# A change to a kernel

A Trainium2 kernel in raw Bass. Each change is traced through the code before it is run; then its result is given, and at the end why.

## The inputs

From the reference program:

~~~python
kernel_name = 'mk_lm_tower_d1_tok_ids256_r4_1782e4'
~~~

The reference program's inputs, by name, type and shape:

~~~text
x: int32 [64, 200]
L0_tok_item_emb: float32 [50001, 64]
L0_tok_pos_emb: float32 [200, 64]
L0_tok_ln0_w: float32 [64]
L0_tok_ln0_b: float32 [64]
L0_tok_cw: float32 [2, 101, 64, 2]
L0_tok_fln_w: float32 [2, 64]
L0_tok_fln_b: float32 [2, 64]
L0_tok_d1_w: float32 [2, 64, 256]
L0_tok_d1_b: float32 [2, 256]
L0_tok_d2_w: float32 [2, 256, 64]
L0_tok_d2_b: float32 [2, 64]
L0_tok_iln_w: float32 [2, 64]
L0_tok_iln_b: float32 [2, 64]
L0_attn_Wq: float32 [64, 512]
L0_attn_Wk: float32 [64, 512]
L0_attn_Wv: float32 [64, 512]
L0_attn_Wo: float32 [512, 64]
L0_ffn_Wr: float32 [64, 8]
L0_ffn_br: float32 [8]
L0_ffn_ln_g: float32 [8, 64]
L0_ffn_ln_b: float32 [8, 64]
L0_ffn_W1: float32 [8, 64, 256]
L0_ffn_b1: float32 [8, 256]
L0_ffn_W2: float32 [8, 256, 64]
L0_ffn_b2: float32 [8, 64]
~~~

## The kernel

This version passes the check below. Parts that the changes do not touch are left out, as marked.

~~~python
from contextlib import ExitStack
import concourse.bass as bass
from concourse import mybir
F32 = mybir.dt.float32
F16 = mybir.dt.float16
I32 = mybir.dt.int32
ALU = mybir.AluOpType
ACT = mybir.ActivationFunctionType
AX_X = mybir.AxisListType.X
RMAX = bass.bass_isa.ReduceOp.max
BATCH = 64
SEQ = 200
HID = 64
DFF = 256
HEADS = 8
# ... lines 16 to 20 left out
TILES = 2 * BATCH
GT = 8
GROUPS = TILES // GT
NC = GT // 2 * S
PT_ = 4
PAIRS = BATCH // 2
AHEAD = 2
# ... lines 28 to 34 left out
def need(eng, sem, value):
    if not (isinstance(value, int) and value <= 0):
        eng.wait_ge(sem, value)
def late(g):
    return not isinstance(g, int) or g >= 2
def first(g):
    return isinstance(g, int) and g == 0
def pipelined(eng, count, unroll, stages):
# ... lines 43 to 48 left out
    def one(step, phase):
        for stage, k in stages:
            if isinstance(step, int) and not 0 <= step - k < count:
                continue
            stage(step - k, (phase - k) % unroll)
    for step in range(start):
        one(step, step % unroll)
# ... lines 56 to 60 left out
    for step in range(start + rounds * unroll, count + lag):
        one(step, step % unroll)
def build(nc, x, emb, pos, ln0_w, ln0_b, cw, fln_w, fln_b, d1_w, d1_b, d2_w, d2_b, iln_w, iln_b,
# ... lines 64 to 67 left out
    def sem(name):
        if name not in names:
            names[name] = ctx.enter_context(nc.semaphore(name))
        return names[name]
# ... lines 72 to 76 left out
    with ctx:
# ... lines 78 to 91 left out
        AS = sb(ctx, "AS", [P, HEADS, HID], F16)
        BS = sb(ctx, "BS", [P, HEADS, HID], F16)
# ... lines 94 to 103 left out
        with ExitStack() as st:
# ... lines 105 to 113 left out
            WX = sb(st, "WX", [HID, 3, HEADS * HID])
            WXT = sb(st, "WXT", [HID, 3, HEADS, 2, HID])
            WO = sb(st, "WO", [HID, HEADS, HID])
            AN = sb(st, "AN", [P, HEADS, HID])
            BN = sb(st, "BN", [P, HEADS, HID])
# ... lines 119 to 126 left out
            TP = pb(st, "TP", [HID, 3, HEADS, HID])
            AP_ = pb(st, "AP_", [P, HEADS, HID])
            BP_ = pb(st, "BP_", [P, HEADS, HID])
# ... lines 130 to 137 left out
            def _(sp):
                small = sem("small_loads")
                n = 0
                with nc.allow_non_contiguous_dma(reason="small parameters"):
                    sp.dma_start(IDX[:], x.rearrange("b (u s) -> s (b u)", u=2)).then_inc(sem("ids_loaded"), 16)
                    todo = [
# ... lines 144 to 152 left out
                        (WO[:], wo.rearrange("(m h) d -> m h d", h=HEADS)),
# ... lines 154 to 193 left out
            def _(pool):
# ... lines 195 to 202 left out
                for g in range(GROUPS):
                    pool.wait_ge(sem(f"gathered{g}"), 16 * GT)
            @block.scalar
            def _(act):
# ... lines 207 to 210 left out
                for g in range(GROUPS):
# ... lines 212 to 214 left out
            def _(pe):
# ... lines 216 to 220 left out
                for i in range(3):
                    for h in range(HEADS):
                        last = nc.tensor.transpose(TP[:, i, h, :], WX[:, i, h::HEADS], EYE[0:HID, 0:HID])
                last.then_inc(sem("wx_transposed"), 1)
                pe.wait_ge(sem("wxt_ready"), 6)
                for h in range(HEADS):
                    last = nc.tensor.matmul(AP_[:, h, :], WXT[:, 0, h, :, :], WXT[:, 1, h, 0, :], start=True, stop=True)
                last.then_inc(sem("a_done"), 1)
                for h in range(HEADS):
# ... lines 230 to 237 left out
            def _(dve):
# ... lines 239 to 247 left out
                for l in range(LAYERS):
                    dve.wait_ge(sem("kernel_summed"), l + 1)
                    link(nc.vector.tensor_copy(KERN[:, l, :], KP[:, l, 0:LAGS]))
                    link(nc.vector.tensor_scalar(KERN[:, l, S - 1:S], KERN[:, l, S - 1:S], 1.0, None, ALU.add))
                    nc.vector.tensor_scalar(KERN[:, l, :], KERN[:, l, :], GAIN[:, l:l + 1], None,
                                            ALU.mult).then_inc(sem("kernel_ready"), 1)
                    link(nc.vector.tensor_scalar(CBIAS[:, l, :], CW0[:, l, :, 0], 1.0, None, ALU.add))
# ... lines 255 to 258 left out
                nc.vector.tensor_tensor(B1S[:], B1S[:], B1P[:], ALU.add)
# ... lines 260 to 283 left out
                def centre(g, b):
# ... lines 285 to 287 left out
                    nc.vector.tensor_tensor(xv, xv, POS[:].unsqueeze(1).broadcast_to([S, GT // 2, 2, HID]),
                                            ALU.add).then_inc(sem("pos_added"), 1)
# ... lines 290 to 292 left out
                    nc.vector.scalar_tensor_tensor(CEN[b][:], SUM[b][:].unsqueeze(2).broadcast_to([S, GT, HID]),
                                                   -1.0 / HID, xg, ALU.mult, ALU.add).then_inc(sem("n_cen"), 1)
                def scale(g, b):
# ... lines 296 to 303 left out
                    link(v.tensor_scalar(SS[:], SS[:], EPS_TOK, None, ALU.add))
                    link(v.tensor_scalar(RS[:].bitcast(I32), SS[:].bitcast(I32), -0.5, float(0x5F3759DF), ALU.mult, ALU.add))
                    for _ in range(4):
                        link(v.tensor_tensor(RT[:], RS[:], RS[:], ALU.mult))
                        link(v.scalar_tensor_tensor(RT[:], RT[:], -0.5, SS[:], ALU.mult, ALU.mult))
                        link(v.scalar_tensor_tensor(RS[:], RT[:], 1.5, RS[:], ALU.add, ALU.mult))
                    v.tensor_tensor(X[0:S, g * GT:(g + 1) * GT, :], CEN[b][:],
                                    RS[:].unsqueeze(2).broadcast_to([S, GT, HID]), ALU.mult)
                for g in range(GROUPS + 1):
                    if g < GROUPS:
# ... lines 314 to 317 left out
        for l in range(LAYERS):
            with ExitStack() as lay:
                with ExitStack() as st:
# ... lines 321 to 326 left out
                    def _(sp):
                        def load(g, b):
                            need(sp, sem("conv_mm"), cb + g - NT + 1 if not isinstance(g, int) or g >= NT else 0)
# ... lines 330 to 351 left out
                    def _(dve):
                        def store(g, b):
                            dve.wait_ge(sem("conv_mm"), cb + g + 1)
                            nc.vector.tensor_tensor(
                                Z[0:S, :, g * CH:(g + 1) * CH].rearrange("s t c -> s c t"), YP[b][:],
                                CBIAS[:, l, g * CH:(g + 1) * CH].unsqueeze(2).broadcast_to([S, CH, TILES]),
                                ALU.add).then_inc(sem("conv_out"), 1)
                        for g in range(CSTEPS):
                            store(g, g % NT)
                with ExitStack() as st:
# ... lines 362 to 375 left out
                    gb = l * GROUPS
                    last_layer = l == LAYERS - 1
                    count = AHEAD if last_layer else GROUPS
                    @block.vector
                    def _(dve):
                        def centre(k, src, g, b):
                            nc.vector.reduce_sum(SUM[b][:, k, :], src, AX_X).then_inc(sem(f"f_sum{k}"), 1)
                            dve.wait_ge(sem(f"f_sum{k}"), gb + g + 1)
                            nc.vector.scalar_tensor_tensor(
                                CEN[b][:, k], SUM[b][:, k, :].unsqueeze(2).broadcast_to([S, GT, HID]),
                                -1.0 / HID, src, ALU.mult, ALU.add).then_inc(sem(f"f_cen{k}"), 1)
# ... lines 387 to 397 left out
                        def residual(g, b):
# ... lines 399 to 402 left out
                            nc.vector.scalar_tensor_tensor(R[b][:], PY[b][:, 0:NC], D2B[:, l:l + 1], XT[b][:], ALU.add,
                                                           ALU.add).then_inc(sem("f_r"), 1)
# ... lines 405 to 407 left out
                        def scale_out(g, b):
# ... lines 409 to 417 left out
                            nc.vector.tensor_tensor(xg, HB[b][:], LASTB[:].unsqueeze(1).broadcast_to([S, GT, HID]),
                                                    ALU.add)
# ... lines 420 to 424 left out
                    def _(act):
                        def square(k, g, b):
                            act.wait_ge(sem(f"f_cen{k}"), gb + g + 1)
                            nc.scalar.activation(SQ[b][:, k], CEN[b][:, k], ACT.Square, scale=HID ** -0.5).then_inc(sem(f"f_sq{k}"), 1)
                        def affine(g, b):
                            act.wait_ge(sem("f_xt"), gb + g + 1)
                            if late(g):
                                act.wait_ge(sem("f_r"), gb + g - 1)
                            nc.scalar.activation(XT[b][:], PT[:, 0:NC], ACT.Identity, bias=FB[:, l:l + 1],
                                                 scale=FW[:, l:l + 1]).then_inc(sem("f_xt_sb"), 1)
# ... lines 435 to 442 left out
                        pipelined(act, count, 2, [(lambda g, b: square(0, g, b), 0), (affine, 1),
                                                   (gelu, 1), (lambda g, b: square(1, g, b), 2)])
                    @block.gpsimd
                    def _(pool):
                        def rstd(k, g, b):
                            pool.wait_ge(sem(f"f_ss{k}"), gb + g + 1)
                            nc.gpsimd.tensor_tensor(RS[b][:, k, :], SS[b][:, k, :], EPS_T[0:S, :], ALU.add).then_inc(sem(f"f_var{k}"), 1)
                            pool.wait_ge(sem(f"f_var{k}"), gb + g + 1)
                            nc.gpsimd.tensor_tensor(RS[b][:, k, :], RS[b][:, k, :], NHALF[0:S, 0:GT],
                                                    ALU.pow).then_inc(sem(f"f_rs{k}"), 1)
                        pipelined(pool, count, 2, [(lambda g, b: rstd(0, g, b), 0), (lambda g, b: rstd(1, g, b), 2)])
                    @block.tensor
                    def _(pe):
                        def transpose_in(g, b):
                            pe.wait_ge(sem("f_norm0"), gb + g + 1)
                            if not first(g):
# ... lines 459 to 463 left out
                        def up(g, b):
                            pe.wait_ge(sem("f_xt_sb"), gb + g + 1)
                            for i in range(4):
                                par, c = divmod(i, 2)
                                if not first(g):
# ... lines 469 to 480 left out
                        def transpose_out(g, b):
                            pe.wait_ge(sem("f_r"), gb + g + 1)
                            if not first(g):
                                pe.wait_ge(sem("f_cen1"), gb + g)
                            for p in range(GT // 2):
                                last = nc.tensor.transpose(PR[:, 2 * p:2 * p + 2, :], R[b][:, p * S:(p + 1) * S],
                                                           EYE[:])
                            last.then_inc(sem("f_rt"), 1)
                        pipelined(pe, count, 2, [(transpose_in, 1), (transpose_out, 2), (up, 1), (down, 1)])
        with ExitStack() as st:
            def two(name, shape, dt=F32):
                return [sb(st, f"{name}_{i}", shape, dt) for i in range(2)]
            SUM, SS, RS = two("a_SUM", [S, PT_]), two("a_SS", [S, PT_]), two("a_RS", [S, PT_])
            CEN, SQ, XN = two("a_CEN", [S, PT_, HID]), two("a_SQ", [S, PT_, HID]), two("a_XN", [S, PT_, 2, HID])
            H2, L2 = two("a_H2", [P, NC], F16), two("a_L2", [P, NC], F16)
            U = two("a_U", [S, PT_, HEADS, HID])
# ... lines 497 to 515 left out
            def exists(p):
                return not isinstance(p, int) or 0 <= p < PAIRS
            def tiles_of(p):
                return X[0:S, ds(p * PT_, PT_), :]
            def grouped(eng, begin, main):
                begin()
                main(0)
                with eng.Fori(1, GROUPS - AHEAD) as g:
                    main(g)
# ... lines 525 to 531 stand in the diff
                    nc.vector.reduce_sum(SUM[b][:], tiles_of(p), AX_X).then_inc(sem("a_sum"), 1)
                    dve.wait_ge(sem("a_sum"), p + 1)
                    nc.vector.scalar_tensor_tensor(CEN[b][:], SUM[b][:].unsqueeze(2).broadcast_to([S, PT_, HID]),
                                                   -1.0 / HID, tiles_of(p), ALU.mult, ALU.add).then_inc(sem("a_cen"), 1)
                def squares(p, b):
                    dve.wait_ge(sem("a_sq"), p + 1)
                    nc.vector.reduce_sum(SS[b][:], SQ[b][:], AX_X).then_inc(sem("a_ss"), 1)
                def scale(p, b):
                    dve.wait_ge(sem("a_rs"), p + 1)
                    if late(p):
                        dve.wait_ge(sem("a_xt"), p - 1)
                    nc.vector.tensor_tensor(XN[b][:], CEN[b][:].unsqueeze(2).broadcast_to([S, PT_, 2, HID]),
                                            RS[b][:].unsqueeze(2).unsqueeze(3).broadcast_to([S, PT_, 2, HID]),
                                            ALU.mult).then_inc(sem("a_norm"), 1)
                def low(p, b):
                    dve.wait_ge(sem("a_h2"), 2 * p + 2)
                    nc.vector.tensor_tensor(L2[b][:], PT[:, 0:NC], H2[b][:], ALU.subtract).then_inc(sem("a_l2"), 1)
                def values(p, b, i):
                    dve.wait_ge(sem("a_u"), p * PT_ + i + 1)
                    nc.vector.tensor_copy(U[b][:, i, :, :].rearrange("s h d -> s (h d)"),
                                          PU[0:S, :]).then_inc(sem("a_u_sb"), 1)
                def query_low(n, h):
                    own, other = slice((h % 2) * HID, (h % 2 + 1) * HID), slice((1 - h % 2) * HID, (2 - h % 2) * HID)
                    ts = TS[h // 2 % 2]
                    dve.wait_ge(sem("a_tcast"), n + 1)
                    nc.vector.tensor_tensor(ts[other, h % 2, :], PTT[own, 0:NC], ts[own, h % 2, :],
                                            ALU.subtract).then_inc(sem("a_tlow"), 1)
                def feed_forward(g, k):
                    v = nc.vector
# ... lines 561 to 568 stand in the diff
                        v.reduce_sum(fSUM[:, i, :], src, AX_X).then_inc(sem(f"x_sum{i}"), 1)
# ... lines 570 to 586 stand in the diff
                def constant(p, b):
                    dve.wait_ge(sem("a_c"), p + 1)
                    nc.vector.tensor_scalar(CB[b][:], PU[:, 2 * P:2 * P + 1], SC[:, 1:2], None, ALU.mult).then_inc(sem("a_cb"), 1)
                def add(p):
                    dve.wait_ge(sem("a_ot"), p + 1)
                    xv = tiles_of(p).rearrange("s (b u) d -> s u b d", u=2)
                    nc.vector.tensor_tensor(xv, xv, PU[0:S, 0:2 * P].rearrange("s (u b d) -> s u b d", u=2, b=2),
                                            ALU.add).then_inc(sem("a_added"), 1)
                def begin():
                    centre(0, 0)
                    squares(0, 0)
                    scale(0, 0)
                    low(0, 0)
                    for i in range(PT_):
                        values(0, 0, i)
                    query_low(0, 0)
                    query_low(1, 1)
                def main(g):
                    for b in range(2):
                        p = 2 * g + b
# ... lines 607 to 620 stand in the diff
                                        dve.wait_ge(sem("x_b"), g)
# ... lines 622 to 633 stand in the diff
            def _(pool):
                def rstd(p, b):
                    pool.wait_ge(sem("a_ss"), p + 1)
                    nc.gpsimd.tensor_tensor(RS[b][:], SS[b][:], EPS_L[0:S, 0:PT_], ALU.add).then_inc(sem("a_var"), 1)
                    pool.wait_ge(sem("a_var"), p + 1)
                    nc.gpsimd.tensor_tensor(RS[b][:], RS[b][:], NHALF[0:S, 0:PT_], ALU.pow).then_inc(sem("a_rs"), 1)
                def feed_forward(g, i):
                    pool.wait_ge(sem(f"x_ss{i}"), g + 1)
                    nc.gpsimd.tensor_tensor(fRS[:, i, :], fSS[:, i, :], EPS_T[0:S, :], ALU.add).then_inc(sem(f"x_var{i}"), 1)
                    pool.wait_ge(sem(f"x_var{i}"), g + 1)
                    nc.gpsimd.tensor_tensor(fRS[:, i, :], fRS[:, i, :], NHALF[0:S, :], ALU.pow).then_inc(sem(f"x_rs{i}"), 1)
                def affine(g):
                    pool.wait_ge(sem("x_norm1"), g + 1)
                    nc.gpsimd.tensor_tensor(fHB[:], fHB[:], LASTW[:].unsqueeze(1).broadcast_to([S, GT, HID]),
                                            ALU.mult).then_inc(sem("x_w"), 1)
                    pool.wait_ge(sem("x_w"), g + 1)
                    nc.gpsimd.tensor_tensor(X[0:S, ds((g + AHEAD) * GT, GT), :], fHB[:],
                                            LASTB[:].unsqueeze(1).broadcast_to([S, GT, HID]),
                                            ALU.add).then_inc(sem("x_b"), 1)
                def main(g):
                    for b in range(2):
                        if exists(2 * g + b + 1):
                            rstd(2 * g + b + 1, 1 - b)
                        if fed(g):
                            feed_forward(g, b)
                    if fed(g):
                        affine(g)
                grouped(pool, lambda: rstd(0, 0), main)
            @block.scalar
            def _(act):
                def square(p, b):
                    act.wait_ge(sem("a_cen"), p + 1)
                    nc.scalar.activation(SQ[b][:], CEN[b][:], ACT.Square, scale=HID ** -0.5).then_inc(sem("a_sq"), 1)
                def high(p, b):
                    act.wait_ge(sem("a_xt"), p + 1)
                    for bb in range(2):
                        cols = slice(bb * SEQ, (bb + 1) * SEQ)
                        nc.scalar.activation(H2[b][:, cols], PT[:, cols], ACT.Identity,
                                             accum_out=XS[b][:, bb:bb + 1]).then_inc(sem("a_h2"), 1)
                def query_high(pair, h):
                    own = slice((h % 2) * HID, (h % 2 + 1) * HID)
# ... lines 675 to 690 stand in the diff
                def tanh(n, k):
                    act.wait_ge(sem("a_s"), n + 1)
                    if late(n):
                        act.wait_ge(sem("a_av"), n - 1)
                    nc.scalar.activation(AT[k][:], PS[k][0:S, :, 0:NC], ACT.Tanh,
                                         scale=SC[0:S, 0:1]).then_inc(sem("a_tanh"), 1)
                def relu(p, b):
                    act.wait_ge(sem("a_av"), (p + 1) * HEADS)
                    if late(p):
                        act.wait_ge(sem("a_ot"), p - 1)
                    act.wait_ge(sem("a_cb"), p + 1)
                    nc.scalar.activation(RO[b][:], PO[:, 0:SEQ], ACT.Relu, bias=CB[b][:], scale=SC[:, 1:2]).then_inc(sem("a_relu"), 1)
                def begin():
                    square(0, 0)
                    high(0, 0)
                    query_high(0, 0)
                    query_high(0, 1)
                def main(g):
                    for b in range(2):
                        p = 2 * g + b
# ... lines 711 to 730 stand in the diff
            def _(pe):
                def transpose_in(p, b):
                    pe.wait_ge(sem("a_norm"), p + 1)
                    if not first(p):
                        pe.wait_ge(sem("a_u_sb"), p * PT_)
                    for i in range(PT_):
                        last = nc.tensor.transpose(PT[:, i * S:(i + 1) * S],
                                                   XN[b][:, i, :, :], EYE[0:S, 0:S])
                    last.then_inc(sem("a_xt"), 1)
                def values(p, b, i):
                    pe.wait_ge(sem("a_l2"), p + 1)
                    if not (isinstance(p, int) and p == 0 and i == 0):
                        pe.wait_ge(sem("a_u_sb"), p * PT_ + i)
                    cols = slice(i * S, (i + 1) * S)
                    nc.tensor.matmul(PU[0:S, :], H2[b][:, cols], BS[:], start=True, stop=False)
                    nc.tensor.matmul(PU[0:S, :], L2[b][:, cols], BS[:], start=False, stop=True).then_inc(sem("a_u"), 1)
                def query(pair, b, h):
                    if not first(pair):
                        pe.wait_ge(sem("a_tlow"), 2 * pair)
                    w = AS[:, h:h + 2, :]
# ... lines 751 to 779 stand in the diff
                        last.then_inc(sem("x_rt"), 1)
                def scores(n, b, h):
                    pe.wait_ge(sem("a_tlow"), n + 1)
                    if late(n):
                        pe.wait_ge(sem("a_tanh"), n - 1)
                    for bb in range(2):
                        for jc in range(2):
                            cols = slice((2 * bb + jc) * S, (2 * bb + jc + 1) * S)
                            o = PS[h % 2][0:S, bb, jc * SEQ:(jc + 1) * SEQ]
                            q = TS[h // 2 % 2][:, h % 2, bb * SEQ:(bb + 1) * SEQ]
                            nc.tensor.matmul(o, H2[b][:, cols], q, start=True, stop=False)
# ... lines 791 to 798 stand in the diff
                    last.then_inc(sem("a_c"), 1)
                def mix(n, b, h):
                    pe.wait_ge(sem("a_tanh"), n + 1)
                    for jc in range(2):
                        for bb in range(2):
                            last = nc.tensor.matmul(PO[bb * HID:(bb + 1) * HID, 0:SEQ], U[b][:, 2 * bb + jc, h, :],
                                                    AT[h % 2][:, bb, jc * SEQ:(jc + 1) * SEQ],
                                                    start=(h == 0 and jc == 0), stop=(h == HEADS - 1 and jc == 1))
                    last.then_inc(sem("a_av"), 1)
                def transpose_out(p, b):
                    pe.wait_ge(sem("a_relu"), p + 1)
                    for u in range(2):
                        last = nc.tensor.transpose(PU[0:S, u * P:(u + 1) * P], RO[b][:, u * S:(u + 1) * S], EYE[:])
                    last.then_inc(sem("a_ot"), 1)
                def begin():
                    transpose_in(0, 0)
                    for i in range(PT_):
                        values(0, 0, i)
                    query(0, 0, 0)
                def main(g):
                    for b in range(2):
                        p = 2 * g + b
                        nxt, nb = p + 1, 1 - b
                        for h in range(HEADS):
                            n = p * HEADS + h
                            if h % 2 == 0:
                                pair = p * (HEADS // 2) + h // 2 + 1
                                if h < HEADS - 2:
                                    query(pair, b, h + 2)
# ... lines 828 to 855 stand in the diff
        zs.close()
        with ExitStack() as st:
            def two(name, shape, dt=F32):
                return [sb(st, f"{name}_{i}", shape, dt) for i in range(2)]
            SUM, SS, RS, RV, VR = (two(f"m_{n}", [S, GT]) for n in ("SUM", "SS", "RS", "RV", "VR"))
            CEN, SQ, XN = two("m_CEN", [S, GT, HID]), two("m_SQ", [S, GT, HID]), two("m_XN", [S, GT, 2, HID])
            H2, L2 = two("m_H2", [P, 2, NC], F16), two("m_L2", [P, 2, NC], F16)
            LOG, EQ, OH1, OH2 = (sb(st, f"m_{n}", [S, GT, EXPERTS]) for n in ("LOG", "EQ", "OH1", "OH2"))
# ... lines 864 to 884 left out
            def exists(g):
                return not isinstance(g, int) or 0 <= g < GROUPS
            @block.sync
            def _(sp):
                for g in range(GROUPS):
                    sp.wait_ge(sem("m_out"), g + 1)
                    sp.dma_start(out_v[:, g * GT:(g + 1) * GT, :], OUT[g % 2][:]).then_inc(sem(f"m_stored{g % 2}"), 16)
                for b in range(2):
                    sp.wait_ge(sem(f"m_stored{b}"), 16 * (GROUPS // 2))
            NR = 20
            @block.vector
            def _(dve):
# ... lines 897 to 903 left out
                def centre(g, b):
                    nc.vector.reduce_sum(SUM[b][:], tiles_of(g), AX_X).then_inc(sem("m_sum"), 1)
                    dve.wait_ge(sem("m_sum"), g + 1)
                    nc.vector.scalar_tensor_tensor(CEN[b][:], SUM[b][:].unsqueeze(2).broadcast_to([S, GT, HID]),
                                                   -1.0 / HID, tiles_of(g), ALU.mult, ALU.add).then_inc(sem("m_cen"), 1)
# ... lines 909 to 916 left out
                def low(g, b):
                    for i in range(2):
                        dve.wait_ge(sem("m_h2"), 2 * g + i + 1)
                        nc.vector.tensor_tensor(L2[b][:, i, :], PT[i][:, 0:NC], H2[b][:, i, :],
                                                ALU.subtract).then_inc(sem("m_l2"), 1)
                def route(g, b, part):
                    step = [NR * g + (0, 7, 13)[part]]
                    def link(ins):
                        ins.then_inc(sem("m_route"), 1)
                        step[0] = step[0] + 1
                        dve.wait_ge(sem("m_route"), step[0])
# ... lines 928 to 931 left out
                    if part == 0:
# ... lines 933 to 936 left out
                        link(v.tensor_tensor(LOG[:], LOG[:], BR[:].unsqueeze(1).broadcast_to([S, GT, EXPERTS]), ALU.add))
# ... lines 938 to 942 left out
                    elif part == 1:
                        link(v.scalar_tensor_tensor(LOG[:], OH1[:], -1e38, LOG[:], ALU.mult, ALU.add))
# ... lines 945 to 950 left out
                    else:
                        dve.wait_ge(sem("m_exp"), g + 1)
                        link(v.tensor_scalar(WA[:], EX[:], 1.0, None, ALU.add))
# ... lines 954 to 957 left out
                        link(v.tensor_tensor(WG[:], OH1[:], OH2[:], ALU.add))
                        if not first(g):
# ... lines 960 to 963 left out
                def weigh(n, e):
# ... lines 965 to 970 left out
                    nc.vector.scalar_tensor_tensor(YW[e % 2][:], PY[:, 0:NC], B2S[:, e:e + 1], WBS[e % 2][:],
                                                   ALU.add, ALU.mult).then_inc(sem("m_yw"), 1)
                def finish(g, b):
                    dve.wait_ge(sem("m_ot"), g + 1)
                    if late(g):
                        if isinstance(g, int):
# ... lines 977 to 979 left out
                    nc.vector.tensor_tensor(OUT[b][:].rearrange("s (k p) d -> s p k d", k=2),
                                            tiles_of(g).rearrange("s (k p) d -> s p k d", k=2),
                                            PT[0][0:S, :].rearrange("s (p k d) -> s p k d", p=GT // 2, k=2),
                                            ALU.add).then_inc(sem("m_out"), 1)
                def begin(g, b):
                    if first(g):
# ... lines 986 to 988 left out
                        low(0, 0)
# ... lines 990 to 992 left out
                def main(g, b):
                    nxt, nb = g + 1, 1 - b
                    for e in range(EXPERTS):
                        n = g * EXPERTS + e
                        if e == 3 and exists(g - 1):
                            finish(g - 1, nb)
                        if exists(nxt):
                            if e == 0:
                                centre(nxt, nb)
                            if e == 1:
                                squares(nxt, nb)
                            if e == 4:
                                scale(nxt, nb)
                            if e == 5:
                                low(nxt, nb)
                        if e > 0:
                            weigh(n - 1, e - 1)
                        elif exists(g - 1):
                            weigh(n - 1, EXPERTS - 1)
                        if exists(nxt) and e >= 5:
                            route(nxt, nb, e - 5)
                pipelined(dve, GROUPS, 2, [(begin, 0), (main, 1)])
                weigh(GROUPS * EXPERTS - 1, EXPERTS - 1)
                finish(GROUPS - 1, (GROUPS - 1) % 2)
            @block.gpsimd
            def _(pool):
                pool.wait_ge(sem("m_init"), 4)
                def rstd(g, b):
                    step = [3 * g]
                    def link(ins):
                        ins.then_inc(sem("m_stat"), 1)
                        step[0] = step[0] + 1
                        pool.wait_ge(sem("m_stat"), step[0])
                    q = nc.gpsimd
                    pool.wait_ge(sem("m_ss"), g + 1)
                    link(q.tensor_tensor(RV[b][:], SS[b][:], EPS_L[0:S, :], ALU.add))
                    link(q.tensor_tensor(VR[b][:], RV[b][:], EPS_L[0:S, :], ALU.mult))
                    link(q.tensor_tensor(VR[b][:], VR[b][:], SS[b][:], ALU.add))
                    q.tensor_tensor(RS[b][:], VR[b][:], NHALF[0:S, 0:GT], ALU.pow).then_inc(sem("m_rs"), 1)
                def logit_scale(g, b):
                    step = [3 * g]
                    def link(ins):
                        ins.then_inc(sem("m_stat2"), 1)
                        step[0] = step[0] + 1
                        pool.wait_ge(sem("m_stat2"), step[0])
# ... lines 1038 to 1046 left out
                def accumulate(n, e, b):
                    pool.wait_ge(sem("m_yw"), n + 1)
                    if e == 0:
                        nc.gpsimd.tensor_tensor(ACC[b][:], YW[0][:], ZERO[:], ALU.add).then_inc(sem("m_acc"), 1)
                    else:
                        pool.wait_ge(sem("m_acc"), n)
                        nc.gpsimd.tensor_tensor(ACC[b][:], ACC[b][:], YW[e % 2][:], ALU.add).then_inc(sem("m_acc"), 1)
                def begin(g, b):
                    if first(g):
                        rstd(0, 0)
                        logit_scale(0, 0)
                        exponent(0, 0)
                def main(g, b):
                    nxt, nb = g + 1, 1 - b
                    for e in range(EXPERTS):
                        n = g * EXPERTS + e
                        if exists(nxt):
                            if e == 2:
                                rstd(nxt, nb)
                            if e == 3:
                                logit_scale(nxt, nb)
                            if e == 7:
                                exponent(nxt, nb)
                        if e > 0:
                            accumulate(n - 1, e - 1, b)
                        elif exists(g - 1):
                            accumulate(n - 1, EXPERTS - 1, nb)
                pipelined(pool, GROUPS, 2, [(begin, 0), (main, 1)])
                accumulate(GROUPS * EXPERTS - 1, EXPERTS - 1, (GROUPS - 1) % 2)
            @block.scalar
            def _(act):
                def square(g, b):
                    act.wait_ge(sem("m_cen"), g + 1)
                    nc.scalar.activation(SQ[b][:], CEN[b][:], ACT.Square, scale=HID ** -0.5).then_inc(sem("m_sq"), 1)
                def high(g, b):
                    act.wait_ge(sem("m_xt"), g + 1)
                    for i in range(2):
                        nc.scalar.copy(H2[b][:, i, :], PT[i][:, 0:NC]).then_inc(sem("m_h2"), 1)
# ... lines 1085 to 1095 left out
                def begin(g, b):
                    if first(g):
                        square(0, 0)
                        high(0, 0)
                        weights(0, 0)
                def main(g, b):
                    nxt, nb = g + 1, 1 - b
                    for e in range(EXPERTS):
                        gelu(g * EXPERTS + e, e)
                        if exists(nxt):
                            if e == 0:
                                square(nxt, nb)
                            if e == 4:
                                high(nxt, nb)
                        if e == 0 and not first(g):
                            weights(g, b)
                pipelined(act, GROUPS, 2, [(begin, 0), (main, 1)])
            @block.tensor
            def _(pe):
                pe.wait_ge(sem("m_init"), 4)
                def transpose_in(g, b):
                    pe.wait_ge(sem("m_norm"), g + 1)
                    if not first(g):
                        pe.wait_ge(sem("m_wt"), g)
                    if not isinstance(g, int) or g >= 2:
# ... lines 1121 to 1138 left out
                def up(n, e, b, i):
                    k, c = divmod(i, 2)
                    if not first(n):
# ... lines 1142 to 1145 left out
                def down(n, e, b, group):
                    if not first(n):
# ... lines 1148 to 1161 left out
                def transpose_out(g, b):
                    pe.wait_ge(sem("m_acc"), EXPERTS * (g + 1))
                    for p in range(GT // 2):
                        last = nc.tensor.transpose(PT[0][0:S, p * P:(p + 1) * P], ACC[b][:, p * S:(p + 1) * S], EYE[:])
                    last.then_inc(sem("m_ot"), 1)
                def begin(g, b):
                    if first(g):
# ... lines 1169 to 1172 left out
                def main(g, b):
                    nxt, nb = g + 1, 1 - b
                    for e in range(EXPERTS):
# ... lines 1176 to 1180 left out
                        elif exists(g - 1):
                            down(n - 1, EXPERTS - 1, nb, g - 1)
                        if e == 0 and not first(g):
                            transpose_weights(g, b)
                        if e == 2 and exists(g - 1):
                            transpose_out(g - 1, nb)
                        if exists(nxt):
                            if e == 4:
                                transpose_in(nxt, nb)
                            if e == 5:
                                logits(nxt, nb)
                pipelined(pe, GROUPS, 2, [(begin, 0), (main, 1)])
                down(GROUPS * EXPERTS - 1, EXPERTS - 1, (GROUPS - 1) % 2, GROUPS - 1)
                transpose_out(GROUPS - 1, (GROUPS - 1) % 2)
# ... lines 1195 to 1230 left out
~~~

## The check

Each version is built for the chip and then run in the instruction-level simulator with its race detector on. The run must end, and the outputs must be finite and agree with the reference within bounds. A version can fail by a data race, a semaphore race, a deadlock, NaN or inf, wrong values, a read of memory that it has not written, or a refusal by the build. The simulator fills memory that was never written with NaN and refuses most reads of bytes that still belong to an earlier tile.

## Change 1, to the kernel above

~~~diff
--- before.py
+++ after.py
@@ -525,7 +525,12 @@
                 for g in range(GROUPS - AHEAD, GROUPS):
                     main(g)
             def fed(g):
-                return not isinstance(g, int) or g + AHEAD < GROUPS
+                return not isinstance(g, int) or 0 <= g < GROUPS - AHEAD
+            def along(step, g, k):
+                if fed(g):
+                    step(g, k)
+                if fed(g - 1):
+                    step(g - 1, 2 * HEADS + k)
             @block.vector
             def _(dve):
                 def centre(p, b):
@@ -561,8 +566,8 @@
                     zg = Z[0:S, ds((g + AHEAD) * GT, GT), :]
                     def wide(t):
                         return t.unsqueeze(2).broadcast_to([S, GT, HID])
-                    if k in (1, 13):
-                        i = k // 13
+                    if k in (2, 15):
+                        i = k // 15
                         src = (zg, PFR)[i]
                         if i:
                             dve.wait_ge(sem("x_rt"), g + 1)
@@ -570,17 +575,17 @@
                         dve.wait_ge(sem(f"x_sum{i}"), g + 1)
                         v.scalar_tensor_tensor(fCEN[:, i], wide(fSUM[:, i, :]), -1.0 / HID, src, ALU.mult,
                                                ALU.add).then_inc(sem(f"x_cen{i}"), 1)
-                    if k in (2, 14):
-                        i = k // 14
+                    if k in (4, 17):
+                        i = k // 17
                         dve.wait_ge(sem(f"x_sq{i}"), g + 1)
                         v.reduce_sum(fSS[:, i, :], fSQ[:, i], AX_X).then_inc(sem(f"x_ss{i}"), 1)
-                    if k in (5, 15):
-                        i = k // 15
+                    if k in (6, 20):
+                        i = k // 20
                         if i and not first(g):
                             dve.wait_ge(sem("x_b"), g)
                         dve.wait_ge(sem(f"x_rs{i}"), g + 1)
                         v.tensor_tensor((fXN, fHB)[i][:], fCEN[:, i], wide(fRS[:, i, :]), ALU.mult).then_inc(sem(f"x_norm{i}"), 1)
-                    if k == 11:
+                    if k == 13:
                         dve.wait_ge(sem("x_y"), g + 1)
                         v.scalar_tensor_tensor(fR[:], PF[:, 0:NC], D2B[:, L1:L1 + 1], fXT[:], ALU.add,
                                                ALU.add).then_inc(sem("x_r"), 1)
@@ -607,14 +612,6 @@
                         nxt, nb = p + 1, 1 - b
                         for h in range(HEADS):
                             n = p * HEADS + h
-                            if h == 4 and exists(nxt):
-                                low(nxt, nb)
-                            if h < HEADS - 2 or exists(nxt):
-                                query_low(n + 2, (h + 2) % HEADS)
-                            if h == 3:
-                                constant(p, b)
-                            if h == 3 and exists(p - 1):
-                                add(p - 1)
                             if exists(nxt):
                                 if h == 0:
                                     if b and not first(g):
@@ -622,12 +619,21 @@
                                     centre(nxt, nb)
                                 if h == 2:
                                     squares(nxt, nb)
-                                if h == 3:
+                                if h == 5:
+                                    low(nxt, nb)
+                            if h < HEADS - 2 or exists(nxt):
+                                query_low(n + 2, (h + 2) % HEADS)
+                            if h == 3:
+                                constant(p, b)
+                                if exists(p - 1):
+                                    add(p - 1)
+                                if exists(nxt):
                                     scale(nxt, nb)
-                                if h >= 4:
-                                    values(nxt, nb, h - 4)
-                            if fed(g):
-                                feed_forward(g, b * HEADS + h)
+                            if h == 0 and not first(p):
+                                values(p, b, PT_ - 1)
+                            if h >= 5 and exists(nxt):
+                                values(nxt, nb, h - 5)
+                            along(feed_forward, g, b * HEADS + h)
                 grouped(dve, begin, main)
                 add(PAIRS - 1)
             @block.gpsimd
@@ -675,16 +681,16 @@
                     act.wait_ge(sem("a_t"), pair + 1)
                     nc.scalar.copy(TS[h // 2 % 2][own, h % 2, :], PTT[own, 0:NC]).then_inc(sem("a_tcast"), 1)
                 def feed_forward(g, k):
-                    if k in (1, 13):
-                        i = k // 13
+                    if k in (3, 16):
+                        i = k // 16
                         act.wait_ge(sem(f"x_cen{i}"), g + 1)
                         nc.scalar.activation(fSQ[:, i], fCEN[:, i], ACT.Square, scale=HID ** -0.5).then_inc(sem(f"x_sq{i}"), 1)
-                    if k == 6:
+                    if k == 7:
                         act.wait_ge(sem("x_xt"), g + 1)
                         nc.scalar.activation(fXT[:], PF[:, 0:NC], ACT.Identity, bias=FB[:, L1:L1 + 1],
                                              scale=FW[:, L1:L1 + 1]).then_inc(sem("x_xt_sb"), 1)
-                    if 7 <= k <= 10:
-                        i = k - 7
+                    if 8 <= k <= 11:
+                        i = k - 8
                         act.wait_ge(sem("x_h"), 4 * g + i + 1)
                         nc.scalar.activation(fG[:, i, :], PF[:, 0:NC], ACT.Gelu,
                                              bias=D1B[:, L1, i % 2:i % 2 + 1]).then_inc(sem("x_g"), 1)
@@ -711,20 +717,17 @@
                         nxt, nb = p + 1, 1 - b
                         for h in range(HEADS):
                             n = p * HEADS + h
-                            k = b * HEADS + h
-                            if h == 4 and exists(nxt):
-                                high(nxt, nb)
                             if h < HEADS - 2 or exists(nxt):
                                 query_high(p * (HEADS // 2) + h // 2 + 1, (h + 2) % HEADS)
-                            if fed(g) and 6 <= k <= 10:
-                                feed_forward(g, k)
                             tanh(n, h % 2)
                             if h == 0 and exists(p - 1):
                                 relu(p - 1, nb)
-                            if h == 1 and exists(nxt):
-                                square(nxt, nb)
-                            if fed(g) and k in (1, 13):
-                                feed_forward(g, k)
+                            if exists(nxt):
+                                if h == 1:
+                                    square(nxt, nb)
+                                if h == 4:
+                                    high(nxt, nb)
+                            along(feed_forward, g, b * HEADS + h)
                 grouped(act, begin, main)
                 relu(PAIRS - 1, (PAIRS - 1) % 2)
             @block.tensor
@@ -751,29 +754,29 @@
                     nc.tensor.matmul(PTT[:, 0:NC], w, H2[b][:], start=True, stop=False)
                     nc.tensor.matmul(PTT[:, 0:NC], w, L2[b][:], start=False, stop=True).then_inc(sem("a_t"), 1)
                 def feed_forward(g, k):
-                    if k == 5:
+                    if k == 7:
                         pe.wait_ge(sem("x_norm0"), g + 1)
                         if not first(g):
                             pe.wait_ge(sem("x_cen1"), g)
                         for p in range(GT // 2):
                             last = nc.tensor.transpose(PF[:, p * S:(p + 1) * S], fXN[:, 2 * p:2 * p + 2, :], EYE[0:S, 0:S])
                         last.then_inc(sem("x_xt"), 1)
-                    if 6 <= k <= 9:
-                        i = k - 6
+                    if 8 <= k <= 11:
+                        i = k - 8
                         if i == 0:
                             pe.wait_ge(sem("x_xt_sb"), g + 1)
                         else:
                             pe.wait_ge(sem("x_g"), 4 * g + i)
                         nc.tensor.matmul(PF[:, 0:NC], D1Z[:, L1, i // 2, i % 2 * P:(i % 2 + 1) * P], fXT[:],
                                          start=True, stop=True).then_inc(sem("x_h"), 1)
-                    if k == 10:
+                    if k == 12:
                         pe.wait_ge(sem("x_g"), 4 * g + 4)
                         for c in range(2):
                             for par in range(2):
                                 last = nc.tensor.matmul(PF[par * HID:(par + 1) * HID, 0:NC], D2[:, L1, c, :],
                                                         fG[:, 2 * par + c, :], start=(c == 0), stop=(c == 1))
                         last.then_inc(sem("x_y"), 1)
-                    if k == 11:
+                    if k == 14:
                         pe.wait_ge(sem("x_r"), g + 1)
                         for p in range(GT // 2):
                             last = nc.tensor.transpose(PFR[:, 2 * p:2 * p + 2, :], fR[:, p * S:(p + 1) * S], EYE[:])
@@ -791,8 +794,6 @@
                             last = nc.tensor.matmul(o, L2[b][:, cols], q, start=False, stop=True)
                     last.then_inc(sem("a_s"), 1)
                 def constant(p, b):
-                    if first(p):
-                        pe.wait_ge(sem("a_u_sb"), PT_)
                     for bb in range(2):
                         last = nc.tensor.matmul(PU[bb * HID:(bb + 1) * HID, 2 * P:2 * P + 1], BSUM[:], XS[b][:, bb:bb + 1],
                                                 start=True, stop=True)
@@ -828,28 +829,30 @@
                                 elif exists(nxt):
                                     query(pair, nb, 0)
                             scores(n, b, h)
-                            if h > 0:
-                                if h == 1 and exists(p - 1):
-                                    pe.wait_ge(sem("a_relu"), p)
-                                if h == 1:
-                                    pe.wait_ge(sem("a_u_sb"), (p + 1) * PT_)
-                                mix(n - 1, b, h - 1)
-                            elif exists(p - 1):
-                                mix(n - 1, nb, HEADS - 1)
-                            if h == 2 and exists(p - 1):
-                                transpose_out(p - 1, nb)
+                            if h == 0:
+                                if exists(p - 1):
+                                    mix(n - 1, nb, HEADS - 1)
+                                if not first(p):
+                                    values(p, b, PT_ - 1)
                             if h == 2:
+                                if exists(p - 1):
+                                    transpose_out(p - 1, nb)
                                 constant(p, b)
                             if exists(nxt):
-                                if h == 3:
+                                if h == 4:
                                     pe.wait_ge(sem("a_cb"), p + 1)
                                     if exists(p - 1):
                                         pe.wait_ge(sem("a_added"), p)
                                     transpose_in(nxt, nb)
-                                if h >= 4:
-                                    values(nxt, nb, h - 4)
-                            if fed(g):
-                                feed_forward(g, b * HEADS + h)
+                                if h >= 5:
+                                    values(nxt, nb, h - 5)
+                            along(feed_forward, g, b * HEADS + h)
+                            if h > 0:
+                                if h == 1:
+                                    pe.wait_ge(sem("a_u_sb"), (p + 1) * PT_)
+                                    if exists(p - 1):
+                                        pe.wait_ge(sem("a_relu"), p)
+                                mix(n - 1, b, h - 1)
                 grouped(pe, begin, main)
                 mix(PAIRS * HEADS - 1, (PAIRS - 1) % 2, HEADS - 1)
                 transpose_out(PAIRS - 1, (PAIRS - 1) % 2)
~~~

### Trace

1. Hunks in diff order.
 - `fed` gains a lower bound, and `along(step, g, k)` is new. It calls `step(g, k)` and `step(g - 1, 16 + k)`.
 - DVE `feed_forward` slots move: 1/13 to 2/15, 2/14 to 4/17, 5/15 to 6/20, 11 to 13. Semaphores are `x_sum*`, `x_cen*`, `x_ss*`, `x_norm*`, `x_r`. Buffers are fSUM, fCEN, fSS, fXN, fHB and fR.
 - DVE `main`: `low` moves from h 4 to 5, and `values` moves from h 4..7 to h 5..7 plus h 0 of the next pair. `scale` stays at h 3, and `along` ends each h.
 - ACT `feed_forward`: 1/13 to 3/16, 6 to 7, 7..10 to 8..11. In `main`, `high` now follows `tanh`.
 - PE `feed_forward`: 5 to 7, 6..9 to 8..11, 10 to 12, 11 to 14 (PF, PFR).
 - PE `constant` loses its first-pair wait.
 - PE `main`: `transpose_in` moves to h 4, `values` to h 5..7 plus h 0, and `mix(n - 1, b, h - 1)` goes to the end of each h.
 - No hunk changes the body of the Pool block.

2. Trip counts of `along`. GROUPS = 128 / 8 = 16, AHEAD = 2, HEADS = 8. `grouped` runs main(0), then the loop over g = 1..13, then 14 and 15. At g = 0, `fed(0)` is true and `fed(-1)` is false. In the loop both calls are made, reaching groups 1..13 and 0..12. At g = 14 only `step(13, 16 + k)` runs, and at 15 nothing runs. Each group 0..13 therefore gets slots 0..31 once, and the increment counts remain one per group. The lower bound is needed for g = 0 and does its job.

3. PU after the removed wait in `constant`. Does `constant(0, 0)` overwrite PU before U is copied? PE at h = 1 issues `pe.wait_ge(sem("a_u_sb"), (p + 1) * PT_)`, which is 4 for p = 0, and `constant` comes at h = 2. The wait is placed after `along` but still inside h = 1. Closed by that line.

4. PU for the delayed fourth value. PE calls `values(p, b, 3)` at h = 0 and waits `a_u_sb` >= 4p + 3, so value 2 has been copied out. DVE copies it at h = 0 of the same pair, with `a_u` >= 4p + 4. `transpose_out(p - 1)` at h = 2 writes PU after the h = 1 wait for 4(p + 1). `values(nxt, nb, 0)` at h = 5 follows the h = 4 waits on `a_cb` and `a_added`. Ordered.

5. L2 for the next pair's query. `query(pair, nb, 0)` is issued at h = 6. Is L2[nb] complete by then? At h = 5 PE ran `values(nxt, nb, 0)`, whose first line is `pe.wait_ge(sem("a_l2"), p + 1)`. DVE issues `low(nxt)` at h = 5, after ACT's `high(nxt)` at h = 4. That closes it, and no cycle arises among the three.

6. PO. The first `mix` of pair p at h = 1 overwrites PO and stands after `pe.wait_ge(sem("a_relu"), p)`. ACT's `relu(p - 1)` at h = 0 needs `a_av` = 8p, supplied by PE's `mix(n - 1, nb, 7)` at h = 0. No hold-up there.

7. The single-buffered f-tiles under overlap.
 - PF: PE slot 7 of group g waits `x_cen1` >= g. DVE made that after `x_rt`, which PE made after `x_r`, so PF and PFR of g - 1 have been read.
 - fXN of g is rewritten at DVE slot 6, after DVE slot 13 of g - 1 waited `x_y`, which lies beyond the transpose.
 - fHB has the `x_b` >= g wait at slot 20.
 - Indices 0 and 1 of fCEN, fSS and fRS are separate.
 - Slots 8..11 alternate by `x_h` and `x_g`.
 No unordered pair shows.

8. Pool's queue against the new DVE slots. Pool's printed order is `rstd(0, 0)`, then per main(g): `rstd(2g+1)`, `feed_forward(g, 0)`, `rstd(2g+2)`, `feed_forward(g, 1)`, `affine(g)`. With g = 0:
 - `rstd(1)` needs `a_ss` >= 2, from DVE pair 0 at h = 2.
 - `feed_forward(0, 0)` needs `x_ss0` >= 1, from DVE slot 4 (b = 0, h = 4).
 - `rstd(2)` needs `a_ss` >= 3, from DVE pair 1 at h = 2.
 - `feed_forward(0, 1)` needs `x_ss1` >= 1, from DVE slot 17, which is 16 + 1, so main(1), b = 0, h = 1.
 - `affine(0)` needs `x_norm1` >= 1, from DVE slot 20, which is 16 + 4, so main(1), b = 0, h = 4.
 Only after that does Pool reach `rstd(3, 1)` in main(1).

9. Does DVE need `rstd(3)` before h = 4 of main(1)? There b = 0, p = 2 and nxt = 3. At h = 2, `squares(3)` raises `a_ss` to 4. At h = 3, `scale(nxt, nb)` is called, and its first line `dve.wait_ge(sem("a_rs"), p + 1)` asks for `a_rs` >= 4. `a_rs` has one increment per `rstd`, and Pool has issued those for pairs 0, 1 and 2, so it stands at 3. The fourth comes from `rstd(3, 1)`, queued behind `affine(0)`, which begins `pool.wait_ge(sem("x_norm1"), g + 1)`.

10. Could another place supply either side? `x_norm1` is raised only by the DVE slot with i = 1, now k = 20, reached through `along` at the end of h = 4. DVE is stopped at h = 3 by its own wait. `a_rs` is raised only in Pool's `rstd`. Each engine runs its own instruction stream in order, so neither can step past its wait. The old slot 15 lay at b = 1, h = 7 of the same main(g), before the next pair's `scale(2g+3)`, so the old order had no such cycle. The move to 20 creates one: DVE waits for Pool's `rstd(3)`, and Pool waits for DVE's slot 20 of group 0.

11. Is anything earlier blocked or raced? In main(0):
 - DVE slot 6 waits `x_rs0`, given by Pool after `x_ss0`.
 - PE slot 7 and ACT slot 7 meet at h = 7.
 - PE slot 12 feeds DVE slot 13 at b = 1, h = 5.
 - PE slot 14 feeds DVE slot 15 at b = 1, h = 7.
 - ACT slot 16 at main(1), h = 0 feeds DVE slot 17.
 All of these are reachable, so execution gets to the cycle of step 9.

12. Weighing. The buffer accesses examined are ordered. The fault is a certain cycle in the first loop trip, g = 1, independent of timing: DVE at `a_rs` >= 4 and Pool at `x_norm1` >= 1. PE and ACT then starve behind them. The forecast is a deadlock.

Verdict before the run: it deadlocks (chance of passing: 3 in 100).

### Result

The version deadlocked.

~~~text
DeadlockException: Deadlock detected!
simulate(): machine quiescent with 12 timeline(s) still parked — deadlock:
  Core 0: DVE waits for PL, PL waits for DVE.
  The program has branches, so an instruction said to be still to come may never run.
  Core 0: DVE is stuck at I-2736 (EventSemaphore, just before kernel.py:548): a_rs (Sem169) is 3 and must be >= 4. PL I-3052 (TensorTensor, kernel.py:645) would add 1, but comes 6 instructions after I-3037, where PL is stuck; 4 more instructions would add to it.
  Core 0: PL is stuck at I-3037 (TensorTensor, kernel.py:653): x_norm1 (Sem197) is 0 and must be >= 1. DVE I-2748 (TensorTensor, kernel.py:587) would add 1, but comes 7 instructions after I-2736, where DVE is stuck; 1 more instruction would add to it.
  Core 0: PE is stuck at I-4098 (EventSemaphore, just before kernel.py:740): a_norm (Sem170) is 3 and must be >= 4. DVE I-2737 (TensorTensor, kernel.py:548) would add 1, but comes 1 instruction after
~~~

## Trying a fix

Steps 8 to 10 found this cycle. The message's a_rs at 3, wanted 4, on DVE is the wait of `scale(3, 1)`; its x_norm1 at 0, wanted 1, on PL is that of `affine(0)`. PE's a_norm wait follows from DVE's stop. Pool's order needs the same delay as slots 17 and 20.

~~~diff
--- before.py
+++ after.py
@@ -659,10 +659,12 @@
                 def main(g):
                     for b in range(2):
+                        if b == 0 and fed(g - 1):
+                            feed_forward(g - 1, 1)
                         if exists(2 * g + b + 1):
                             rstd(2 * g + b + 1, 1 - b)
-                        if fed(g):
-                            feed_forward(g, b)
-                    if fed(g):
-                        affine(g)
+                        if b == 0 and fed(g):
+                            feed_forward(g, 0)
+                        if b == 0 and fed(g - 1):
+                            affine(g - 1)
                 grouped(pool, lambda: rstd(0, 0), main)
             @block.scalar
~~~

Pool now meets DVE's order: slot 17 of g - 1, `squares(2g+1)`, slot 4 of g, slot 20 of g - 1, `squares(2g+2)`. `affine(g - 1)` precedes the `x_b` >= g wait at b = 1. Groups 0 to 13 each run once, the last in main(14). The risk is a fault further on, in the loop or left-out lines, which the deadlock hid; a pass is likely. Chance of passing: 86 in 100.

The patched version passed the check.

The run confirms that Pool's new order removes the deadlock and that the check finds nothing else; the patched version was not run on a chip. The patch cures the fault and takes back no slot move: Pool follows the delay that `along` gives the other engines. It drops no wait and adds none. The only change in Pool's instruction order is that `affine(g - 1)` now comes after `rstd(2g+1)` and `feed_forward(g, 0)`. `feed_forward(g, 0)` keeps its place, and `feed_forward(g - 1, 1)` still stands between `rstd(2g)` and `rstd(2g+1)`. The sentence before the patch that Pool's order needs the delay of slot 17 as well is therefore too strong: only the delay of slot 20 called for a move. The printed lines show no other place to mend.

## Why change 1 failed

The rule comes from the code and the message: two in-order streams must not each stop at a wait whose increment the other has queued behind its own stop. The Trainium skill's TensorE page makes VectorE and GpSimdE queues strict FIFO, so a chip would hang too; not run.

Before the change, both halves of a group's feed-forward and its `affine` lay inside one `main(g)` on every engine. Pool's order therefore agreed with DVE's without any line that stated it, and no wait guarded that agreement.

The trace in hindsight. Steps 8 to 10 decided it, and they hold: they set Pool's order beside the DVE slots and found the two waits at which the run stopped. Step 2 is loose where it says that the increment counts remain one per group: `x_h` and `x_g` rise by four per group, and what stays the same is that each slot runs once. Step 11 claimed that execution reaches the cycle, and the message settles this by stopping DVE and Pool at those waits. The trace named no second fault, and the run of the patched version showed none. The closures in steps 3 to 7 on PU, L2, PO and the f-tiles lie in code that the patched version keeps, and that version passed the simulator, which settles nothing about a chip.

To carry over. When a software-pipelined step is delayed into the next loop trip on some engines, lay the order of every engine that shares its semaphores beside it, including one whose block is unchanged, and check that no wait for the delayed step precedes an increment needed before it.
